# Sharing the dense layer's residual adds between GpSimd and VectorE, with new add counters and a reordered statistics loop

A Trainium2 kernel in raw Bass, reviewed for correctness before it was run.

## The reference

~~~python
import numpy as np
import jax
import jax.numpy as jnp
def _softmax(x, axis=-1):
    return jax.nn.softmax(x, axis=axis)
def _gelu(x):
    return jax.nn.gelu(x, approximate=True)
def _silu(x):
    return jax.nn.silu(x)
def _sigmoid(x):
    return jax.nn.sigmoid(x)
def _layernorm(x, axis=-1, eps=1e-5):
    m = jnp.mean(x, axis=axis, keepdims=True)
    v = jnp.var(x, axis=axis, keepdims=True)
    return (x - m) / jnp.sqrt(v + eps)
def _scatter_add(tgt, idx, src, axis=0):
    return tgt.at[idx].add(src)
def _segment_sum(src, seg, n):
    return jax.ops.segment_sum(src, seg, n)
kernel_name = 'mk_conv_preact_d4_conv_nchw32_7b67e4'
def setup_inputs(seed: int = 0):
    np.random.seed(seed)
    _w = jnp.asarray
    def _rec_inputs():
        import jax
        import jax.numpy as jnp
        _gk = jax.random.key(seed)
        x = -0.0001329 + 0.9999 * jax.random.normal(jax.random.fold_in(_gk, 1), (8, 32, 384, 384), jnp.float32)
        return x
    x = _rec_inputs()
    def _L0_conv_setup():
        import jax, jax.numpy as jnp
        import numpy as np
        from jax import lax
        B, C, H, W = (16, 32, 384, 384)
        NK = 32
        K = 3
        HID = 128
        key = jax.random.key(seed)
        ks = jax.random.split(key, 5)
        x = jax.random.normal(ks[0], (B, C, H, W), dtype=jnp.float32)
        w1 = jax.random.normal(ks[1], (C, HID), dtype=jnp.float32) * (1.0 / np.sqrt(C))
        b1 = jnp.zeros((HID,), dtype=jnp.float32)
        w2 = jax.random.normal(ks[2], (HID, NK * K * K), dtype=jnp.float32) * (1.0 / np.sqrt(HID))
        b2 = jnp.zeros((NK * K * K,), dtype=jnp.float32)
        return {'x': x, 'w1': w1, 'b1': b1, 'w2': w2, 'b2': b2}
    _L0_conv_all = _L0_conv_setup()
    _L0_conv_in = {k: v for k, v in _L0_conv_all.items() if k in ('w1', 'b1', 'w2', 'b2', )}
    del _L0_conv_all
    def _L1_conv_setup():
        import jax, jax.numpy as jnp
        import numpy as np
        from jax import lax
        def ste_sign(t):
            return t + lax.stop_gradient(jnp.sign(t) - t)
        key = jax.random.key(seed)
        kx, kw = jax.random.split(key)
        x = jax.random.normal(kx, (8, 32, 384, 384), dtype=jnp.float32)
        W = jax.random.normal(kw, (32, 32, 3, 3), dtype=jnp.float32)
        return {'x': x, 'W': W}
    _L1_conv_all = _L1_conv_setup()
    _L1_conv_in = {k: v for k, v in _L1_conv_all.items() if k in ('W', )}
    del _L1_conv_all
    def _L2_conv_setup():
        import jax, jax.numpy as jnp
        import numpy as np
        from jax import lax
        B, C, H, W = (16, 32, 384, 384)
        NK = 32
        K = 3
        HID = 128
        key = jax.random.key(seed)
        ks = jax.random.split(key, 5)
        x = jax.random.normal(ks[0], (B, C, H, W), dtype=jnp.float32)
        w1 = jax.random.normal(ks[1], (C, HID), dtype=jnp.float32) * (1.0 / np.sqrt(C))
        b1 = jnp.zeros((HID,), dtype=jnp.float32)
        w2 = jax.random.normal(ks[2], (HID, NK * K * K), dtype=jnp.float32) * (1.0 / np.sqrt(HID))
        b2 = jnp.zeros((NK * K * K,), dtype=jnp.float32)
        return {'x': x, 'w1': w1, 'b1': b1, 'w2': w2, 'b2': b2}
    _L2_conv_all = _L2_conv_setup()
    _L2_conv_in = {k: v for k, v in _L2_conv_all.items() if k in ('w1', 'b1', 'w2', 'b2', )}
    del _L2_conv_all
    def _L3_conv_setup():
        import jax, jax.numpy as jnp
        import numpy as np
        from jax import lax
        B, C, H, W = (16, 32, 384, 384)
        NK = 32
        K = 3
        HID = 128
        key = jax.random.key(seed)
        ks = jax.random.split(key, 5)
        x = jax.random.normal(ks[0], (B, C, H, W), dtype=jnp.float32)
        w1 = jax.random.normal(ks[1], (C, HID), dtype=jnp.float32) * (1.0 / np.sqrt(C))
        b1 = jnp.zeros((HID,), dtype=jnp.float32)
        w2 = jax.random.normal(ks[2], (HID, NK * K * K), dtype=jnp.float32) * (1.0 / np.sqrt(HID))
        b2 = jnp.zeros((NK * K * K,), dtype=jnp.float32)
        return {'x': x, 'w1': w1, 'b1': b1, 'w2': w2, 'b2': b2}
    _L3_conv_all = _L3_conv_setup()
    _L3_conv_in = {k: v for k, v in _L3_conv_all.items() if k in ('w1', 'b1', 'w2', 'b2', )}
    del _L3_conv_all
    return {
        "x": x,
        "L0_conv_w1": _L0_conv_in["w1"],
        "L0_conv_b1": _L0_conv_in["b1"],
        "L0_conv_w2": _L0_conv_in["w2"],
        "L0_conv_b2": _L0_conv_in["b2"],
        "L1_conv_W": _L1_conv_in["W"],
        "L2_conv_w1": _L2_conv_in["w1"],
        "L2_conv_b1": _L2_conv_in["b1"],
        "L2_conv_w2": _L2_conv_in["w2"],
        "L2_conv_b2": _L2_conv_in["b2"],
        "L3_conv_w1": _L3_conv_in["w1"],
        "L3_conv_b1": _L3_conv_in["b1"],
        "L3_conv_w2": _L3_conv_in["w2"],
        "L3_conv_b2": _L3_conv_in["b2"],
    }
def reference(x, L0_conv_w1, L0_conv_b1, L0_conv_w2, L0_conv_b2, L1_conv_W, L2_conv_w1, L2_conv_b1, L2_conv_w2, L2_conv_b2, L3_conv_w1, L3_conv_b1, L3_conv_w2, L3_conv_b2):
    import jax
    import jax.numpy as jnp
    def _L0_conv_ref(x, w1, b1, w2, b2):
        import jax, jax.numpy as jnp
        import numpy as np
        from jax import lax
        B, C, H, W = (16, 32, 384, 384)
        NK = 32
        K = 3
        HID = 128
        b, c, h, w = x.shape
        pooled = x.mean(axis=(2, 3))
        hdn = jax.nn.relu(pooled @ w1 + b1)
        kernels = (hdn @ w2 + b2).reshape(b, NK, K, K)
        xg = x[:, :NK].reshape(1, b * NK, h, w)
        wgt = kernels.reshape(b * NK, 1, K, K)
        pad = K // 2
        out = lax.conv_general_dilated(xg, wgt, window_strides=(1, 1), padding=[(pad, pad), (pad, pad)], feature_group_count=b * NK, dimension_numbers=('NCHW', 'OIHW', 'NCHW'))
        return out.reshape(b, NK, h, w)
    def _L1_conv_ref(x, W):
        import jax, jax.numpy as jnp
        import numpy as np
        from jax import lax
        def ste_sign(t):
            return t + lax.stop_gradient(jnp.sign(t) - t)
        xb = ste_sign(x)
        wb = ste_sign(W)
        out = lax.conv_general_dilated(xb, wb, window_strides=(1, 1), padding=[(1, 1), (1, 1)], dimension_numbers=('NCHW', 'OIHW', 'NCHW'))
        return out
    def _L2_conv_ref(x, w1, b1, w2, b2):
        import jax, jax.numpy as jnp
        import numpy as np
        from jax import lax
        B, C, H, W = (16, 32, 384, 384)
        NK = 32
        K = 3
        HID = 128
        b, c, h, w = x.shape
        pooled = x.mean(axis=(2, 3))
        hdn = jax.nn.relu(pooled @ w1 + b1)
        kernels = (hdn @ w2 + b2).reshape(b, NK, K, K)
        xg = x[:, :NK].reshape(1, b * NK, h, w)
        wgt = kernels.reshape(b * NK, 1, K, K)
        pad = K // 2
        out = lax.conv_general_dilated(xg, wgt, window_strides=(1, 1), padding=[(pad, pad), (pad, pad)], feature_group_count=b * NK, dimension_numbers=('NCHW', 'OIHW', 'NCHW'))
        return out.reshape(b, NK, h, w)
    def _L3_conv_ref(x, w1, b1, w2, b2):
        import jax, jax.numpy as jnp
        import numpy as np
        from jax import lax
        B, C, H, W = (16, 32, 384, 384)
        NK = 32
        K = 3
        HID = 128
        b, c, h, w = x.shape
        pooled = x.mean(axis=(2, 3))
        hdn = jax.nn.relu(pooled @ w1 + b1)
        kernels = (hdn @ w2 + b2).reshape(b, NK, K, K)
        xg = x[:, :NK].reshape(1, b * NK, h, w)
        wgt = kernels.reshape(b * NK, 1, K, K)
        pad = K // 2
        out = lax.conv_general_dilated(xg, wgt, window_strides=(1, 1), padding=[(pad, pad), (pad, pad)], feature_group_count=b * NK, dimension_numbers=('NCHW', 'OIHW', 'NCHW'))
        return out.reshape(b, NK, h, w)
    def _gn(v, G=16, eps=1e-5):
        B_, C_, H_, W_ = v.shape
        g = v.reshape(B_, G, C_ // G, H_, W_)
        m = jnp.mean(g, axis=(2, 3, 4), keepdims=True)
        s = jnp.var(g, axis=(2, 3, 4), keepdims=True)
        return ((g - m) / jnp.sqrt(s + eps)).reshape(v.shape)
    def _ln_c(v, eps=1e-6):
        m = jnp.mean(v, axis=1, keepdims=True)
        s = jnp.var(v, axis=1, keepdims=True)
        return (v - m) / jnp.sqrt(s + eps)
    def _ln_t(v, eps=1e-5):
        m = jnp.mean(v, axis=-1, keepdims=True)
        s = jnp.var(v, axis=-1, keepdims=True)
        return (v - m) / jnp.sqrt(s + eps)
    def _to_tokens(v):
        B_, C_, H_, W_ = v.shape
        return v.reshape(B_, C_, H_ * W_).transpose(0, 2, 1)
    def _from_tokens(t, like):
        B_, C_, H_, W_ = like.shape
        return t.transpose(0, 2, 1).reshape(B_, C_, H_, W_)
    x = x + _L0_conv_ref(_gn(x), L0_conv_w1, L0_conv_b1, L0_conv_w2, L0_conv_b2)
    x = x + _L1_conv_ref(_gn(x), L1_conv_W)
    x = x + _L2_conv_ref(_gn(x), L2_conv_w1, L2_conv_b1, L2_conv_w2, L2_conv_b2)
    x = x + _L3_conv_ref(_gn(x), L3_conv_w1, L3_conv_b1, L3_conv_w2, L3_conv_b2)
    return x
_drawn_inputs = setup_inputs
def setup_inputs(seed=0):
    import zlib
    import numpy as np
    out = dict(_drawn_inputs(seed))
    spreads = {'L0_conv_b1': (0.0, 0.1),
     'L0_conv_b2': (0.0, 0.1),
     'L2_conv_b1': (0.0, 0.736),
     'L2_conv_b2': (0.0, 0.497),
     'L3_conv_b1': (0.0, 0.712),
     'L3_conv_b2': (0.0, 0.469)}
    factors = {'L2_conv_w1': 64.0, 'L2_conv_w2': 4.727, 'L3_conv_w1': 64.0, 'L3_conv_w2': 4.706}
    for name, (base, spread) in spreads.items():
        noise = np.random.default_rng([zlib.crc32(name.encode()), seed]).standard_normal(out[name].shape)
        drawn = base * np.exp(spread * noise) if base else spread * noise
        out[name] = jnp.asarray(drawn.astype(out[name].dtype))
    for name, factor in factors.items():
        out[name] = (out[name] * factor).astype(out[name].dtype)
    return out
~~~

## The kernel before

This version passed the check below.

Parts that the change does not touch are left out, as marked.

~~~python
from contextlib import ExitStack
import numpy as np
import concourse.bass as bass
from concourse import mybir
from concourse.alu_op_type import AluOpType as ALU
ACT = mybir.ActivationFunctionType
AX = mybir.AxisListType
F32 = mybir.dt.float32
F16 = mybir.dt.float16
BF16 = mybir.dt.bfloat16
F8 = mybir.dt.float8e4
U8 = mybir.dt.uint8
B, C, H, W = 8, 32, 384, 384
HID = 128
TAPS = 9
S = 16
R = 8
CH = 1
P = S * CH * R
HV = C // CH
G = H // R
WS = W // S
N = G * WS
THIRDS = 3
KN = N // THIRDS
LAYERS = 4
DENSE = 1
DEPTHWISE = [0, 2, 3]
ND = len(DEPTHWISE)
GN_EPS = 1e-5
PAIRS = C // 2
STEP_MEANS, STEP_VAR, STEP_TAPS = PAIRS - 4, PAIRS - 3, PAIRS - 2
AHEAD_FIRST = 4
AHEAD_ACT = [(AHEAD_FIRST + i, i % 2) for i in range(PAIRS)]
AHEAD_WITH = [2, 6, 9, 13]
AHEAD_DVE = [(AHEAD_FIRST + PAIRS + n, 2) for n in range(len(AHEAD_WITH))]
AHEAD_LATE = [(AHEAD_FIRST + PAIRS + len(AHEAD_WITH) + n, (0, 2, 1)[n % 3]) for n in range(8)]
AHEAD = AHEAD_ACT + AHEAD_DVE + AHEAD_LATE
AHEAD_SLOTS = 3
LATE_WITH = [0, 1, 2, 4, 5, 6, 8, 9]
ARRIVE_WITH = 10
DVE_AHEAD = C - len(AHEAD_ACT)
LOAD_WITH = [g + (3 if 2 * g < AHEAD_FIRST else 7) for g in range(PAIRS)]
BATCH_PAIRS = 2
BATCHES = PAIRS // BATCH_PAIRS
BATCH_CH = 2 * BATCH_PAIRS
HALO_SLOTS = 3
W_CHUNKS = 2
TOP, BOTTOM, LEFT, RIGHT, CORNERS, ONES_ROW = 0, 16, 32, 40, 48, 52
HALF = P // 2
SP_COPIES = 8
POOL_COPIES = 8
SUBS = 32
WINDOWS = 6
WROWS = G // WINDOWS
WN = WROWS * WS
PITCH = WS + 1
PLANE = (WROWS + 2) * PITCH
STAGED = (G + 2) * PITCH
GROUPS = 4
D_SLOTS = 3
D_HALVES = 2
D_CH = C // D_HALVES
A_HALO = 0
A_W = A_HALO + HALO_SLOTS * BATCH_PAIRS * N * 4
A_STAGE = A_W + W_CHUNKS * (BATCH_CH + BATCH_PAIRS) * P * 4
A_END = A_STAGE + 2 * (BATCH_CH * STAGED + 4)
SIGN_BYTES = SUBS * PLANE + 64
A_SIGN = 0
A_DSTAGE = A_SIGN + 2 * SIGN_BYTES
A_D = A_DSTAGE + SUBS * WN * 2
A_DENSE_END = A_D + D_SLOTS * D_CH * WN * 2
ARENA = max(A_END, A_DENSE_END)
STAGE_BYTES = BATCH_CH * STAGED + 4
C_ONES = 0
C_SEL = C_ONES + P
C_OUTSIDE = C_SEL + ND * P
C_INSIDE = C_OUTSIDE + 4
C_DENSE = C_INSIDE + 4
C_MASKS = C_DENSE + 16 * TAPS
C_KEPT = C_DENSE
M_TY, M_TX = 3 * R, 3 * 4
M_BAND = 2 * (M_TY + M_TX) + 1
MASKS = M_BAND + 2 * P
C_ALL = C_MASKS + MASKS
def places():
# ... lines 87 to 89 left out
    for base in (0, HALF):
# ... lines 91 to 96 left out
        for n, at in enumerate(((-1, -1), (-1, S), (R, -1), (R, S))):
            halo[base + CORNERS + n] = at
    return center, halo
def shape_constants():
    center, halo = places()
# ... lines 102 to 105 left out
    def taps_masks(at, place, second):
        first = C_MASKS + second * (M_TY + M_TX)
        ty = np.zeros((3, R), np.float32)
        tx = np.zeros((3, 4), np.float32)
# ... lines 110 to 115 left out
        for j in range(S):
            near[j] = abs(x - j) <= 1
        cst[at, first:first + M_TY] = ty.reshape(-1)
        cst[at, first + M_TY:first + M_TY + M_TX] = tx.reshape(-1)
        cst[at, C_MASKS + M_BAND + second * P:C_MASKS + M_BAND + (second + 1) * P] = near.reshape(-1)
    for p in range(P):
# ... lines 122 to 161 left out
def conv_preact_kernel(nc, x, w1, b1, w2, b2, w_dense, consts, out):
    ctx = ExitStack()
    with ctx:
        def sb(name, shape, dt):
            return ctx.enter_context(nc.sbuf_tensor(name, shape, dt))
        def sem(name):
            return ctx.enter_context(nc.semaphore(name))
# ... lines 169 to 198 left out
        acc = ctx.enter_context(nc.psum_tensor("acc", [P, 8, 512], F32))
        signs = nc.dram_tensor("signs", [P, C, STAGED // 2], F16, kind="Internal").ap()
        dense_out = nc.dram_tensor("dense_out", [WINDOWS, P, C, WN], F16, kind="Internal").ap()
# ... lines 202 to 213 left out
        d_stage = part(A_DSTAGE, SUBS * WN * 2, F16).rearrange("p (u n) -> p u n", u=SUBS)
        d_in = part(A_D, D_SLOTS * D_CH * WN * 2, F16).rearrange("p (k c n) -> p k c n", k=D_SLOTS, c=D_CH)
        raw = dense_stats[:].rearrange("p c w s -> p (c w s)")[:, 0:C * TAPS]
        raw_masks = arena[:, A_STAGE // 4:A_STAGE // 4 + MASKS]
# ... lines 218 to 252 left out
        taps_ready = sem("taps_ready")
        center_ready = sem("center_ready")
        halo_w_ready = sem("halo_w_ready")
        acc_full = [sem(f"acc_full{k}") for k in range(THIRDS)]
        acc_free = [sem(f"acc_free{k}") for k in range(THIRDS)]
        halo_sides = [sem(f"halo_sides{k}") for k in range(HALO_SLOTS)]
        halo_corners = [sem(f"halo_corners{k}") for k in range(HALO_SLOTS)]
        border_done = sem("border_done")
        ring_ready = sem("ring_ready")
        stage_clean = sem("stage_clean")
        sign_half = sem("sign_half")
        neg_sum_ready = sem("neg_sum_ready")
        neg_seen = sem("neg_seen")
        sign_ready = sem("sign_ready")
        sign_out = [sem(f"sign_out{k}") for k in range(2)]
        sign_loaded = [sem(f"sign_loaded{k}") for k in range(2)]
        dense_full = sem("dense_full")
        dense_seen = sem("dense_seen")
        d_written = [sem(f"d_written{k}") for k in range(2)]
        d_loaded = [sem(f"d_loaded{k}") for k in range(D_SLOTS)]
        d_added = sem("d_added")
        d_added_last = sem("d_added_last")
        dve_link = sem("dve_link")
        act_link = sem("act_link")
        pool_link = sem("pool_link")
        LINEAR = [(TOP, S, 7, R, -WS), (BOTTOM, S, 0, R, WS), (LEFT, R, (S - 1) * R, 1, -1), (RIGHT, R, 0, 1, 1)]
        CORNER = [(CORNERS, 1, P - 1, 1, -WS - 1), (CORNERS + 1, 1, R - 1, 1, -WS + 1),
                  (CORNERS + 2, 1, (S - 1) * R, 1, WS - 1), (CORNERS + 3, 1, 0, 1, WS + 1)]
        def copy_halo(eng, kinds, bt, done):
            slot, first = bt % HALO_SLOTS, bt % BATCHES * BATCH_CH
            d = bt // BATCHES
            of = x[d // ND].rearrange("p c g w -> p c (g w)") if d % ND == 0 else y
            for row, n, source, step, move in kinds:
                size = N - abs(move)
                d0, s0 = max(-move, 0), max(move, 0)
                for odd in range(2):
                    at = odd * HALF + row
                    eng.dma_start(
                        halo[at:at + n, slot, :, d0:d0 + size],
                        of[source:source + (n - 1) * step + 1:step, first + odd:first + odd + 3:2, s0:s0 + size])\
                        .then_inc(done[slot], 16)
        def wait_evicted(eng, pairs):
            for k in range(THIRDS):
                eng.wait_ge(acc_free[k], pairs)
        def wait_ahead(eng, s, entry):
            slot = entry[1]
            order = [e for e in AHEAD if e[1] == slot]
            eng.wait_ge(ahead_in[slot], 16 * (s * len(order) + order.index(entry) + 1))
        def load(eng, s, g):
            at = slice(2 * g, 2 * g + 2)
            eng.dma_start(y[:, at, :].rearrange("p c n -> p (c n)"),
                          x[s, :, at].rearrange("p c g w -> p (c g w)")).then_inc(loaded[g], 16)
        def store(eng, s, g):
            wait_evicted(eng, (s * ND + ND - 1) * PAIRS + g + 1)
            at = slice(2 * g, 2 * g + 2)
            eng.dma_start(out[s, :, at].rearrange("p c g w -> p (c g w)"),
                          y[:, at, :].rearrange("p c n -> p (c n)")).then_inc(stored[g], 16)
        def load_next(eng, s, g):
            eng.wait_ge(stored[g], 16 * (s + 1))
            load(eng, s + 1, g)
        def load_ahead(eng, s, entry):
            if s < B - 1:
                c, slot = entry
                order = [e for e in AHEAD if e[1] == slot]
                at = order.index(entry)
                if at > 0 and order[at - 1] in AHEAD_ACT:
                    eng.wait_ge(act_stat, stat_count(act_channels, s, 0) + AHEAD_ACT.index(order[at - 1]) + 1)
                elif at > 0:
                    eng.wait_ge(dve_ahead, s * DVE_AHEAD + (AHEAD_DVE + AHEAD_LATE).index(order[at - 1]) + 1)
                eng.dma_start(ahead[slot], x[s + 1, :, c].rearrange("p g w -> p (g w)")).then_inc(ahead_in[slot], 16)
        def wait_halo_source(eng, bt):
            d, b = bt // BATCHES, bt % BATCHES
            s, li = d // ND, d % ND
            if bt >= HALO_SLOTS:
                eng.wait_ge(acc_full[THIRDS - 1], 2 * BATCH_PAIRS * (bt - HALO_SLOTS + 1))
            if li == 1:
                eng.wait_ge(d_added, (s + 1) * (WINDOWS * D_HALVES - 1))
                eng.wait_ge(d_added_last, s + 1)
                eng.wait_ge(ring_ready, s + 1)
            elif li == 2:
                wait_evicted(eng, (d - 1) * PAIRS + (b + 1) * BATCH_PAIRS)
        block = ctx.enter_context(nc.Block())
        @block.sync
        def _(sp):
            def halos(bt):
                wait_halo_source(sp, bt)
                copy_halo(sp, LINEAR, bt, halo_sides)
            def write_signs(s, b):
                sp.wait_ge(sign_ready, s * PAIRS + (b + 1) * BATCH_PAIRS)
                first = A_STAGE + (b % 2) * STAGE_BYTES
                src = part(first, STAGE_BYTES, F16)[:, 0:BATCH_CH * STAGED // 2]
                for a in range(2):
                    to = signs[a * 64:(a + 1) * 64, b * BATCH_CH:(b + 1) * BATCH_CH, :]
                    sp.dma_start(to.rearrange("(i j) c n -> j i (c n)", j=S), src[a:P:2, :])\
                        .then_inc(sign_out[b % 2], 16)
            def load_signs(s, w):
                done = s * WINDOWS + w
                if w >= 2:
                    sp.wait_ge(dense_full, 4 * GROUPS * (done - 1))
                for a in range(2):
                    for b in range(2):
                        q, p2 = 64 * a + 32 * b, 64 * a + b
                        sp.dma_start(
                            sign_pairs[w % 2][q:q + 32, 0:SUBS * PLANE // 2].rearrange("p (u n) -> p u n", u=SUBS),
                            signs[p2:p2 + 63:2, :, w * WROWS * PITCH // 2:(w * WROWS * PITCH + PLANE) // 2]
                            .rearrange("u c n -> c u n")).then_inc(sign_loaded[w % 2], 16)
            def load_dense(s, w):
                for k in range(2):
                    sp.wait_ge(d_written[k], 64 * (s * WINDOWS + w + 1))
                for half in range(D_HALVES):
                    n = w * D_HALVES + half
                    if n >= D_SLOTS:
                        sp.wait_ge(d_added, s * (WINDOWS * D_HALVES - 1) + n - D_SLOTS + 1)
                    for a in range(2):
                        src = dense_out[w, a * 64:(a + 1) * 64, half * D_CH:(half + 1) * D_CH, :]
                        sp.dma_start(d_in[a:P:2, n % D_SLOTS].rearrange("p c n -> p (c n)"),
                                     src.rearrange("(i j) c n -> j i (c n)", j=S)).then_inc(d_loaded[n % D_SLOTS], 16)
            for g in range(PAIRS):
                load(sp, 0, g)
            sp.wait_ge(cleared, 3)
            for bt in range(HALO_SLOTS):
                halos(bt)
            for s in range(B):
                first = s * ND * BATCHES
                for b in range(BATCHES):
                    if b + HALO_SLOTS < BATCHES:
                        halos(first + b + HALO_SLOTS)
                    write_signs(s, b)
                sp.wait_ge(acc_full[THIRDS - 1], 2 * (s * ND + 1) * PAIRS)
                for k in range(2):
                    sp.wait_ge(sign_out[k], 16 * 2 * (BATCHES // 2) * (s + 1))
                load_signs(s, 0)
                load_signs(s, 1)
                for w in range(WINDOWS):
                    if w + 2 < WINDOWS:
                        load_signs(s, w + 2)
                    load_dense(s, w)
                first += BATCHES
                halos(first)
                load_ahead(sp, s, AHEAD_ACT[0])
                load_ahead(sp, s, AHEAD_ACT[1])
                for b in range(1, HALO_SLOTS):
                    halos(first + b)
                sp.wait_ge(means_ready, s * ND + 2)
                load_ahead(sp, s, AHEAD_DVE[0])
                for b in range(BATCHES):
                    if b < BATCHES - 1:
                        load_ahead(sp, s, AHEAD_ACT[2 * b + 2])
                    if b in (1, 3, 5):
                        load_ahead(sp, s, AHEAD_DVE[b // 2 + 1])
                    halos(first + b + HALO_SLOTS)
                    if b < BATCHES - 1:
                        load_ahead(sp, s, AHEAD_ACT[2 * b + 3])
                    if b == BATCHES - 1:
                        load_ahead(sp, s, AHEAD_LATE[1])
                        load_ahead(sp, s, AHEAD_LATE[0])
                first += BATCHES
                load_ahead(sp, s, AHEAD_LATE[2])
                for b in range(BATCHES):
                    for n in range(AHEAD_SLOTS, len(AHEAD_LATE)):
                        if LATE_WITH[n - AHEAD_SLOTS] // BATCH_PAIRS == b:
                            load_ahead(sp, s, AHEAD_LATE[n])
                    if b + HALO_SLOTS < BATCHES or s < B - 1:
                        halos(first + b + HALO_SLOTS)
            for g in range(PAIRS):
                sp.wait_ge(stored[g], 16 * B)
        @block.gpsimd
        def _(pool):
            nc.gpsimd.memset(arena[:, A_HALO // 4:A_W // 4], 1.0).then_inc(cleared, 1)
            nc.gpsimd.memset(arena[:, A_W // 4:A_STAGE // 4], 0.0).then_inc(cleared, 1)
            nc.gpsimd.memset(b2_sb[:], 0.0).then_inc(cleared, 1)
            pool.wait_ge(cleared, 3)
            links = [0]
            def clean_stage(s):
                pool.wait_ge(act_stat, stat_count(act_channels, s, 0))
                if s > 0:
                    pool.wait_ge(dve_ahead, s * DVE_AHEAD - AHEAD_FIRST)
                nc.gpsimd.memset(arena[:, A_STAGE // 4:(A_STAGE + 2 * STAGE_BYTES) // 4], 0.0).then_inc(stage_clean, 1)
            def corners(bt):
                wait_halo_source(pool, bt)
                copy_halo(pool, CORNER, bt, halo_corners)
            def border(bt):
                d, b = bt // BATCHES, bt % BATCHES
                slot, turn = bt % HALO_SLOTS, bt // HALO_SLOTS + 1
                pool.wait_ge(fill_ready, d + 1)
                pool.wait_ge(halo_sides[slot], 16 * SP_COPIES * turn)
                pool.wait_ge(halo_corners[slot], 16 * POOL_COPIES * turn)
                for kinds in ((0, 1), (2, 3)):
                    for q in range(BATCH_PAIRS):
                        of = halo[:, slot, q]
                        by_patch = of.rearrange("p (g w) -> p g w", w=WS)
                        strips = (of[:, 0:WS], of[:, N - WS:N], by_patch[:, :, 0], by_patch[:, :, WS - 1])
                        for kind in kinds:
                            pair = b * BATCH_PAIRS + q
                            fix = nc.gpsimd.tensor_scalar(
                                strips[kind], strips[kind], cst[:, C_INSIDE + kind:C_INSIDE + kind + 1],
                                fill[:, d % 2, kind, pair:pair + 1], ALU.mult, ALU.add)
                    if kinds[0] == 0:
                        fix.then_inc(pool_link, 1)
                        links[0] += 1
                        pool.wait_ge(pool_link, links[0])
                fix.then_inc(border_done, 1)
            for bt in range(HALO_SLOTS):
                corners(bt)
            clean_stage(0)
            for s in range(B):
                for li in range(ND):
                    first = (s * ND + li) * BATCHES
                    if li == 1:
                        for n in range(WINDOWS * D_HALVES - 1):
                            w, half = n // D_HALVES, n % D_HALVES
                            uses = s * (WINDOWS * D_HALVES // D_SLOTS) + n // D_SLOTS + 1
                            pool.wait_ge(d_loaded[n % D_SLOTS], 16 * 2 * uses)
                            at = y[:, half * D_CH:(half + 1) * D_CH, w * WN:(w + 1) * WN]
                            nc.gpsimd.tensor_tensor(at, d_in[:, n % D_SLOTS], at, ALU.add).then_inc(d_added, 1)
                        for b in range(HALO_SLOTS):
                            corners(first + b)
                    if li == 1 or s == 0 and li == 0:
                        border(first)
                        border(first + 1)
                    else:
                        border(first + 1)
                    follows = li == 1 or li == 2 and s < B - 1
                    for b in range(BATCHES):
                        if b + HALO_SLOTS < BATCHES or follows:
                            corners(first + b + HALO_SLOTS)
                        if li == 2 and s < B - 1 and b == LATE_WITH[-1] // BATCH_PAIRS + 1:
                            clean_stage(s + 1)
                        if b + 2 < BATCHES or b + 2 == BATCHES and follows:
                            border(first + b + 2)
        @block.scalar
        def _(act):
            act.dma_start(cst[:], consts[:, 0:C_KEPT]).then_inc(params_in, 16)
            act.dma_start(raw_masks, consts[:, C_MASKS:C_ALL]).then_inc(params_in, 16)
            act.dma_start(dense_taps, consts[:, C_DENSE:C_MASKS]).then_inc(params_in, 16)
            with nc.allow_non_contiguous_dma(reason="once, 16 KB each"):
# ... lines 489 to 513 left out
            def evict(d, g):
                for k in range(THIRDS):
                    if evictor(d, g, k) == "act":
                        act.wait_ge(acc_full[k], 2 * (d * PAIRS + g + 1))
                        nc.scalar.activation(
                            y[:, 2 * g:2 * g + 2, k * KN:(k + 1) * KN], acc[:, 2 * k:2 * k + 2, 0:KN], ACT.Identity,
                            accum_out=sums[:, g, k:k + 1] if d % ND == 0 else None).then_inc(acc_free[k], 1)
            def pair_signs(s, g):
                act.wait_ge(neg_sum_ready, s * PAIRS + g + 1)
# ... lines 523 to 535 left out
            def dense(s):
                for w in range(WINDOWS):
                    for bi in range(GROUPS):
                        n = (s * WINDOWS + w) * GROUPS + bi
                        half = bi // 2
                        if bi % 2 == 0:
                            act.wait_ge(d_written[half], 64 * (s * WINDOWS + w))
                        for part_ in range(2):
                            act.wait_ge(dense_full, 4 * n + 2 * (part_ + 1))
# ... lines 545 to 548 left out
                        if bi % 2 == 1:
                            act.wait_ge(dense_seen, 2 * (n + 1))
                            for a in range(2):
                                for b in range(2):
                                    q, p2 = 64 * a + 32 * b, 64 * a + b + 32 * half
                                    act.dma_start(
                                        dense_out[w, p2:p2 + 31:2].rearrange("u c n -> c u n"),
                                        d_stage[q:q + 32, half * 16:(half + 1) * 16, :]).then_inc(d_written[half], 16)
                for k in range(2):
                    act.wait_ge(d_written[k], 64 * WINDOWS * (s + 1))
                act.wait_ge(dense_seen, 2 * GROUPS * WINDOWS * (s + 1))
                nc.scalar.activation(arena[:, A_HALO // 4:A_W // 4],
                                     cst[:, 0:1].to_broadcast([P, (A_W - A_HALO) // 4]),
# ... lines 562 to 593 left out
        def _(dve):
            links = [0]
            def link(ins):
                ins.then_inc(dve_link, 1)
                links[0] += 1
                dve.wait_ge(dve_link, links[0])
            term = dense_stats[:].rearrange("p c w s -> p (c w s)")[:, C * TAPS:2 * C * TAPS]
            raw3 = raw.rearrange("p (o t) -> p o t", t=TAPS)
            term3 = term.rearrange("p (o t) -> p o t", t=TAPS)
            dve.wait_ge(params_in, 16 * (3 + 4 * ND))
            nc.vector.tensor_copy(masks[:], raw_masks[:, 0:M_BAND])
            nc.vector.tensor_copy(near[:].rearrange("p k m -> p (k m)"), raw_masks[:, M_BAND:MASKS])\
                .then_inc(masks_ready, 1)
            nc.vector.memset(acc[:, 7, :], 0.0)
            dve.wait_ge(dense_in, 16 * 4)
            link(nc.vector.tensor_scalar(term, raw, 0.0, None, ALU.is_lt))
            link(nc.vector.scalar_tensor_tensor(raw, raw, 0.0, term, ALU.is_gt, ALU.subtract))
# ... lines 611 to 625 left out
            shift_mask = masks[:, M_BAND - 1:M_BAND]
            def turn(of, src, to, n):
                rows = src.rearrange("p c (y x) -> p c y x", x=3)
                for tx in range(3):
                    link(nc.vector.copy_predicated(
                        to, mask[of][1][:, 4 * tx:4 * tx + 4].unsqueeze(1).unsqueeze(1).to_broadcast([P, n, 3, 4]),
                        rows[:, :, :, tx].unsqueeze(3).to_broadcast([P, n, 3, 4])))
            def by_row(of, src, to, n):
                for ty in range(3):
                    link(nc.vector.copy_predicated(
                        to, mask[of][0][:, ty * R:(ty + 1) * R].unsqueeze(1).unsqueeze(1).to_broadcast([P, n, 4, R]),
                        src[:, :, ty, :].unsqueeze(3).to_broadcast([P, n, 4, R])))
            def by_column(of, src, to, n):
                return nc.vector.tensor_tensor(
                    to.rearrange("p c (a b) -> p c a b", a=4),
                    src.rearrange("p c x i -> p c (x i)").unsqueeze(2).to_broadcast([P, n, 4, 4 * R]),
                    mask[of][2].rearrange("p (a b) -> p a b", a=4).unsqueeze(1).to_broadcast([P, n, 4, 4 * R]), ALU.mult)
            def center_weights(d, chunk, parts=1):
                slot = chunk % W_CHUNKS
                before = (d * BATCHES + chunk - W_CHUNKS + 1) * BATCH_PAIRS
                if before > 0:
                    dve.wait_ge(acc_full[THIRDS - 1], 2 * before)
                by_row("c", turned_c[:, chunk * BATCH_CH:(chunk + 1) * BATCH_CH], spread_c, BATCH_CH)
                step = BATCH_CH // parts
# ... lines 650 to 666 left out
            def ahead_stats(s, entry):
                c, slot = entry
                wait_ahead(dve, s, entry)
                channel_stats(c, ahead[slot], dve_ahead)
            by_tap = ps_taps.rearrange("p (c t) -> p c t", t=TAPS)
            def deviations(d):
                li = d % ND
                of = agg_x if li == 0 else agg
                dve.wait_ge(means_ready, d + 1)
                link(nc.vector.tensor_tensor(newton[:], of[:, :, 0], ps_gmean, ALU.subtract))
                link(nc.vector.tensor_tensor(spread[:], newton[:], newton[:], ALU.mult))
                nc.vector.scalar_tensor_tensor(spread[:], of[:, :, 1], 1.0 if li == 2 else 1.0 / N, spread[:],
                                               ALU.mult, ALU.add).then_inc(spread_ready, 1)
                link(nc.vector.tensor_copy(gmean[:], ps_gmean))
                link(nc.vector.scalar_tensor_tensor(pooled[:], ps_half, 2.0, gmean[:], ALU.mult, ALU.subtract))
# ... lines 682 to 684 left out
            def variances(d):
                dve.wait_ge(group_var_ready, d + 1)
                nc.vector.tensor_scalar(var[:], ps_var, 1.0, GN_EPS, ALU.mult, ALU.add).then_inc(var_ready, 1)
            def hidden_layer(d):
                li = d % ND
                dve.wait_ge(std_ready, d + 1)
                link(nc.vector.reciprocal(rstd[:], std[:]))
                link(nc.vector.scalar_tensor_tensor(newton[:], rstd[:], -0.5, rstd[:], ALU.mult, ALU.mult))
# ... lines 693 to 697 left out
                nc.vector.tensor_scalar(hidden[:], hid_sum[:].to_broadcast([HID, P]), b1_sb[:, li:li + 1], 0.0,
                                        ALU.add, ALU.max).then_inc(hidden_ready, 1)
            def turn_centers(chans):
                n = chans.stop - chans.start
                link(nc.vector.tensor_tensor(taps[:, chans], by_tap[:, chans],
# ... lines 703 to 705 left out
            def first_centers(d):
                dve.wait_ge(taps_ready, d + 1)
                turn_centers(slice(0, BATCH_CH))
                center_weights(d, 0, BATCH_PAIRS)
# ... lines 710 to 724 left out
            def evict(d, g):
                li = d % ND
                for k in range(THIRDS):
                    if evictor(d, g, k) == "dve":
                        dve.wait_ge(acc_full[k], 2 * (d * PAIRS + g + 1))
                        at = y[:, 2 * g:2 * g + 2, k * KN:(k + 1) * KN]
                        if li == 0:
                            nc.vector.tensor_scalar(at, acc[:, 2 * k:2 * k + 2, 0:KN], 1.0, None, ALU.mult, ALU.add,
                                                    accum_out=sums[:, g, k:k + 1]).then_inc(acc_free[k], 1)
                        else:
                            nc.vector.tensor_copy(at, acc[:, 2 * k:2 * k + 2, 0:KN]).then_inc(acc_free[k], 1)
            def pair_parts(d, g):
                for k in range(THIRDS):
                    dve.wait_ge(acc_free[k], d * PAIRS + g + 1)
                    for e in range(2):
                        last = nc.vector.bn_stats(pair_stats[:, g % 2, e, k, :], y[:, 2 * g + e, k * KN:(k + 1) * KN])
                return last
            def pair_aggregate(g):
                for e in range(2):
                    last = nc.vector.bn_aggr(agg[:, 2 * g + e, :],
                                             pair_stats[:, g % 2, e].rearrange("p k s -> p (k s)"))
                return last
            def depthwise(d):
                s, li = d // ND, d % ND
# ... lines 749 to 754 left out
                for g in range(PAIRS):
                    chunk = g // BATCH_PAIRS + 1
                    if chunk < BATCHES:
                        if g % BATCH_PAIRS == 0:
                            center_weights(d, chunk)
                        else:
                            halo_weights(chunk)
                    evict(d, g)
# ... lines 763 to 765 left out
                    if li == 1 and s < B - 1 and g in AHEAD_WITH:
                        ahead_stats(s, AHEAD_DVE[AHEAD_WITH.index(g)])
                    if li == 2 and s < B - 1:
                        if g in LATE_WITH:
                            ahead_stats(s, AHEAD_LATE[LATE_WITH.index(g)])
                        elif ARRIVE_WITH <= g < ARRIVE_WITH + AHEAD_FIRST // 2:
                            dve.wait_ge(loaded[g - ARRIVE_WITH], 16 * (s + 2))
                            for c in (2 * (g - ARRIVE_WITH), 2 * (g - ARRIVE_WITH) + 1):
                                channel_stats(c, y[:, c], dve_ahead)
                        if g == STEP_MEANS:
                            deviations(d + 1)
                        if g == STEP_VAR:
                            variances(d + 1)
                            hidden_layer(d + 1)
                        if g == STEP_TAPS:
                            first_centers(d + 1)
                            first_halos()
                if d % ND == 1:
                    link(pair_parts(d, PAIRS - 1))
                    link(pair_aggregate(PAIRS - 1))
                    dve.sem_inc(dve_stat, C)
            def window_stats(w, half):
                for c in range(half * D_CH, (half + 1) * D_CH):
                    last = nc.vector.bn_stats(dense_stats[:, c, w, :], y[:, c, w * WN:(w + 1) * WN])
                return last
            def dense(s):
                adds = WINDOWS * D_HALVES - 1
                for w in range(WINDOWS - 1):
                    for half in range(D_HALVES):
                        dve.wait_ge(d_added, s * adds + w * D_HALVES + half + 1)
                        window_stats(w, half)
                w, n = WINDOWS - 1, WINDOWS * D_HALVES - 1
                dve.wait_ge(d_loaded[n % D_SLOTS], 16 * 2 * (s + 1) * (WINDOWS * D_HALVES // D_SLOTS))
                nc.vector.memset(acc[:, 7, C * TAPS:C * TAPS + (BATCH_CH + BATCH_PAIRS) * 4 * R], 0.0)
                at = y[:, D_CH:C, w * WN:(w + 1) * WN]
                nc.vector.tensor_tensor(at, d_in[:, n % D_SLOTS], at, ALU.add).then_inc(d_added_last, 1)
                dve.wait_ge(d_added_last, s + 1)
                window_stats(w, 1)
                dve.wait_ge(d_added, (s + 1) * adds)
                link(window_stats(w, 0))
                of = dense_stats[:].rearrange("p c w (e k) -> p c (w e) k", k=3)
                means, spreads = of[:, :, :, 1], of[:, :, :, 2]
                mean, spread_of = agg[:, :, 0], agg[:, :, 1]
                link(nc.vector.tensor_reduce(mean, means, AX.X, ALU.add))
                link(nc.vector.tensor_scalar(mean, mean, 1.0 / (2 * WINDOWS), None, ALU.mult))
                link(nc.vector.tensor_tensor(means, means, mean.unsqueeze(2).to_broadcast([P, C, 2 * WINDOWS]),
                                             ALU.subtract))
                link(nc.vector.scalar_tensor_tensor(means, means, float(WN // 2), means, ALU.mult, ALU.mult))
                link(nc.vector.tensor_tensor(spreads, spreads, means, ALU.add))
                link(nc.vector.tensor_reduce(spread_of, spreads, AX.X, ALU.add))
                dve.sem_inc(dve_stat, C)
            for c in dve_channels(0, 0):
                dve.wait_ge(loaded[c // 2], 16)
                channel_stats(c, y[:, c], dve_stat)
            for s in range(B):
                for li in range(ND):
                    if li == 1:
                        dense(s)
                    depthwise(s * ND + li)
        @block.tensor
        def _(pe):
            pe.wait_ge(setup_done, 2)
            def both(src):
                pairs = src.rearrange("p (g e) -> p g e", e=2)
                return [pairs[:, :, e].unsqueeze(2).to_broadcast([P, PAIRS, 2]) for e in range(2)]
            def turn_over(bank, count):
                for _ in range(count):
                    nc.tensor.matmul(acc[:, bank, 0:KN], ones, cst[:, C_SEL:C_SEL + KN], start=True, stop=True)
            def group_sums(to, src):
                for e, cols in enumerate(both(src)):
                    last = nc.tensor.matmul(to, ones, cols, start=e == 0, stop=e == 1)
                return last
            def means(d):
                s, li = d // ND, d % ND
                of = (agg_x if li == 0 else agg)[:, :, 0]
                pe.wait_ge(act_stat, stat_count(act_channels, s, li))
                pe.wait_ge(dve_stat, stat_count(dve_channels, s, li))
# ... lines 843 to 850 left out
            def tap_products(d):
# ... lines 852 to 854 left out
                nc.tensor.matmul(ps_taps, hidden[:], w2_sb[:, li, :], start=False, stop=True).then_inc(taps_ready, 1)
            def sign_sums(s, g, rows, first, last):
                ins = nc.tensor.matmul(ps_sign[:, g, :], ones[rows], sums[rows, g, :], start=first, stop=last)
                ins.then_inc(neg_sum_ready if last else sign_half, 1)
            def sign_wait(s, g):
                wait_evicted(pe, s * ND * PAIRS + g + 1)
                if s * PAIRS + g > 0:
                    pe.wait_ge(neg_seen, s * PAIRS + g)
            def depthwise(d):
                s, li = d // ND, d % ND
                if d == 0 or li > 0:
                    if li == 1:
                        pe.wait_ge(d_added_last, s + 1)
                        turn_over(0, 12)
                    elif li == 2:
# ... lines 870 to 934 left out
                if d % ND == 0:
                    sign_wait(d // ND, PAIRS - 1)
                    sign_sums(d // ND, PAIRS - 1, slice(0, P), True, True)
            def source(w, bi, bj, count, di, dj):
                row, col = bi + di, bj + dj
                up, left = row // GROUPS, col // 8
# ... lines 941 to 943 left out
            def dense(s):
# ... lines 945 to 947 left out
                for w in range(WINDOWS):
                    pe.wait_ge(sign_loaded[w % 2], 64 * (s * (WINDOWS // 2) + w // 2 + 1))
                    for bi in range(GROUPS):
                        n = (s * WINDOWS + w) * GROUPS + bi
# ... lines 952 to 975 left out
def kernel(**inputs):
# ... lines 977 to 988 left out
    aps = {name: nc.dram_tensor(name, a.shape, mybir.dt.from_np(a.dtype), kind="ExternalInput").ap()
           for name, a in arrays.items()}
    out = nc.dram_tensor("out", (B, P, HV, G, WS), F32, kind="ExternalOutput").ap()
# ... lines 992 to 997 left out
~~~

## The change

The dense layer adds twelve half-window tiles from `d_in` into `y` per sample, and GpSimd performed eleven of them. The change moves tiles 7 and 9 to VectorE and splits the last tile between the two engines, so that the chain of adds ends sooner. A new semaphore `d_added_dve` counts VectorE's full adds; the helper `wait_added` translates a tile number into the right wait, and `wait_all_added` waits for all adds of a sample. VectorE's statistics loop takes its own tile first in windows 3 and 4, which gives GpSimd time to finish the other half.

~~~diff
--- before.py
+++ after.py
@@ -60,8 +60,11 @@
 GROUPS = 4
 D_SLOTS = 3
 D_HALVES = 2
 D_CH = C // D_HALVES
+D_LAST = WINDOWS * D_HALVES - 1
+D_BY_DVE = [D_LAST - 4, D_LAST - 2]
+D_BY_POOL = [n for n in range(D_LAST) if n not in D_BY_DVE]
 A_HALO = 0
 A_W = A_HALO + HALO_SLOTS * BATCH_PAIRS * N * 4
 A_STAGE = A_W + W_CHUNKS * (BATCH_CH + BATCH_PAIRS) * P * 4
 A_END = A_STAGE + 2 * (BATCH_CH * STAGED + 4)
@@ -270,8 +273,9 @@
         dense_seen = sem("dense_seen")
         d_written = [sem(f"d_written{k}") for k in range(2)]
         d_loaded = [sem(f"d_loaded{k}") for k in range(D_SLOTS)]
         d_added = sem("d_added")
+        d_added_dve = sem("d_added_dve")
         d_added_last = sem("d_added_last")
         dve_link = sem("dve_link")
         act_link = sem("act_link")
         pool_link = sem("pool_link")
@@ -319,16 +323,30 @@
                     eng.wait_ge(act_stat, stat_count(act_channels, s, 0) + AHEAD_ACT.index(order[at - 1]) + 1)
                 elif at > 0:
                     eng.wait_ge(dve_ahead, s * DVE_AHEAD + (AHEAD_DVE + AHEAD_LATE).index(order[at - 1]) + 1)
                 eng.dma_start(ahead[slot], x[s + 1, :, c].rearrange("p g w -> p (g w)")).then_inc(ahead_in[slot], 16)
+        def wait_added(eng, s, n):
+            if n in D_BY_DVE:
+                eng.wait_ge(d_added_dve, s * len(D_BY_DVE) + D_BY_DVE.index(n) + 1)
+            else:
+                eng.wait_ge(d_added, s * (len(D_BY_POOL) + 1) + D_BY_POOL.index(n) + 1)
+        def wait_all_added(eng, s):
+            eng.wait_ge(d_added, (s + 1) * (len(D_BY_POOL) + 1))
+            eng.wait_ge(d_added_dve, (s + 1) * len(D_BY_DVE))
+            eng.wait_ge(d_added_last, s + 1)
+        def add_dense(n, first, count):
+            w, half = n // D_HALVES, n % D_HALVES
+            at = y[:, half * D_CH + first:half * D_CH + first + count, w * WN:(w + 1) * WN]
+            return at, d_in[:, n % D_SLOTS, first:first + count]
+        def wait_dense_loaded(eng, s, n):
+            eng.wait_ge(d_loaded[n % D_SLOTS], 16 * 2 * (s * (WINDOWS * D_HALVES // D_SLOTS) + n // D_SLOTS + 1))
         def wait_halo_source(eng, bt):
             d, b = bt // BATCHES, bt % BATCHES
             s, li = d // ND, d % ND
             if bt >= HALO_SLOTS:
                 eng.wait_ge(acc_full[THIRDS - 1], 2 * BATCH_PAIRS * (bt - HALO_SLOTS + 1))
             if li == 1:
-                eng.wait_ge(d_added, (s + 1) * (WINDOWS * D_HALVES - 1))
-                eng.wait_ge(d_added_last, s + 1)
+                wait_all_added(eng, s)
                 eng.wait_ge(ring_ready, s + 1)
             elif li == 2:
                 wait_evicted(eng, (d - 1) * PAIRS + (b + 1) * BATCH_PAIRS)
         block = ctx.enter_context(nc.Block())
@@ -361,9 +379,9 @@
                     sp.wait_ge(d_written[k], 64 * (s * WINDOWS + w + 1))
                 for half in range(D_HALVES):
                     n = w * D_HALVES + half
                     if n >= D_SLOTS:
-                        sp.wait_ge(d_added, s * (WINDOWS * D_HALVES - 1) + n - D_SLOTS + 1)
+                        wait_added(sp, s, n - D_SLOTS)
                     for a in range(2):
                         src = dense_out[w, a * 64:(a + 1) * 64, half * D_CH:(half + 1) * D_CH, :]
                         sp.dma_start(d_in[a:P:2, n % D_SLOTS].rearrange("p c n -> p (c n)"),
                                      src.rearrange("(i j) c n -> j i (c n)", j=S)).then_inc(d_loaded[n % D_SLOTS], 16)
@@ -458,14 +476,12 @@
             for s in range(B):
                 for li in range(ND):
                     first = (s * ND + li) * BATCHES
                     if li == 1:
-                        for n in range(WINDOWS * D_HALVES - 1):
-                            w, half = n // D_HALVES, n % D_HALVES
-                            uses = s * (WINDOWS * D_HALVES // D_SLOTS) + n // D_SLOTS + 1
-                            pool.wait_ge(d_loaded[n % D_SLOTS], 16 * 2 * uses)
-                            at = y[:, half * D_CH:(half + 1) * D_CH, w * WN:(w + 1) * WN]
-                            nc.gpsimd.tensor_tensor(at, d_in[:, n % D_SLOTS], at, ALU.add).then_inc(d_added, 1)
+                        for n in D_BY_POOL + [D_LAST]:
+                            wait_dense_loaded(pool, s, n)
+                            to, add = add_dense(n, *((0, D_CH) if n < D_LAST else (D_CH // 2, D_CH // 2)))
+                            nc.gpsimd.tensor_tensor(to, add, to, ALU.add).then_inc(d_added, 1)
                         for b in range(HALO_SLOTS):
                             corners(first + b)
                     if li == 1 or s == 0 and li == 0:
                         border(first)
@@ -783,27 +799,37 @@
                 if d % ND == 1:
                     link(pair_parts(d, PAIRS - 1))
                     link(pair_aggregate(PAIRS - 1))
                     dve.sem_inc(dve_stat, C)
-            def window_stats(w, half):
-                for c in range(half * D_CH, (half + 1) * D_CH):
+            def window_stats(w, chans):
+                for c in chans:
                     last = nc.vector.bn_stats(dense_stats[:, c, w, :], y[:, c, w * WN:(w + 1) * WN])
                 return last
             def dense(s):
-                adds = WINDOWS * D_HALVES - 1
-                for w in range(WINDOWS - 1):
-                    for half in range(D_HALVES):
-                        dve.wait_ge(d_added, s * adds + w * D_HALVES + half + 1)
-                        window_stats(w, half)
-                w, n = WINDOWS - 1, WINDOWS * D_HALVES - 1
-                dve.wait_ge(d_loaded[n % D_SLOTS], 16 * 2 * (s + 1) * (WINDOWS * D_HALVES // D_SLOTS))
+                for n in range(D_LAST - 1):
+                    w, half = n // D_HALVES, n % D_HALVES
+                    if n + 1 in D_BY_DVE:
+                        half = 1
+                        n += 1
+                        wait_dense_loaded(dve, s, n)
+                        to, add = add_dense(n, 0, D_CH)
+                        nc.vector.tensor_tensor(to, add, to, ALU.add).then_inc(d_added_dve, 1)
+                    elif n in D_BY_DVE:
+                        half = 0
+                        n -= 1
+                    wait_added(dve, s, n)
+                    window_stats(w, range(half * D_CH, (half + 1) * D_CH))
+                w = WINDOWS - 1
                 nc.vector.memset(acc[:, 7, C * TAPS:C * TAPS + (BATCH_CH + BATCH_PAIRS) * 4 * R], 0.0)
-                at = y[:, D_CH:C, w * WN:(w + 1) * WN]
-                nc.vector.tensor_tensor(at, d_in[:, n % D_SLOTS], at, ALU.add).then_inc(d_added_last, 1)
+                wait_dense_loaded(dve, s, D_LAST)
+                to, add = add_dense(D_LAST, 0, D_CH // 2)
+                nc.vector.tensor_tensor(to, add, to, ALU.add).then_inc(d_added_last, 1)
                 dve.wait_ge(d_added_last, s + 1)
-                window_stats(w, 1)
-                dve.wait_ge(d_added, (s + 1) * adds)
-                link(window_stats(w, 0))
+                window_stats(w, range(D_CH, D_CH + D_CH // 2))
+                wait_added(dve, s, D_LAST - 1)
+                window_stats(w, range(D_CH))
+                wait_all_added(dve, s)
+                link(window_stats(w, range(D_CH + D_CH // 2, C)))
                 of = dense_stats[:].rearrange("p c w (e k) -> p c (w e) k", k=3)
                 means, spreads = of[:, :, :, 1], of[:, :, :, 2]
                 mean, spread_of = agg[:, :, 0], agg[:, :, 1]
                 link(nc.vector.tensor_reduce(mean, means, AX.X, ALU.add))
~~~

## The check

The check is the build for the chip, then a run in the instruction-level simulator with its race detector on. The run must end, and the outputs must be finite and agree with the reference within bounds. The ways it can end:

A. it passes
B. a data race: two accesses to the same memory (SBUF, PSUM or DRAM) that nothing orders, a PSUM bank conflict among them
C. a semaphore race: a wait that different increments can meet, or an increment or clear that is not ordered with a wait and can change what the wait sees
D. deadlock or hang: instructions wait on each other for ever, whether the build finds the cycle, the simulator stops, or the run times out
E. NaN or inf turns up in an output or on the way
F. wrong values: finite, but they differ from the reference by more than the check allows
G. a read of memory that was never written or still holds another tile's data, or an access out of bounds
H. the build refuses the kernel: no space, an operand or instruction that the hardware rules do not allow, or a check of the builder such as low-precision accumulation
I. the chip stops the program with an error

## The review, before the run

**Constants.** `D_LAST` is 11, `D_BY_DVE` is [7, 9], and `D_BY_POOL` is [0..6, 8, 10]. Per sample `d_added` rises by 10 (nine full tiles plus GpSimd's part of tile 11), `d_added_dve` by 2 and `d_added_last` by 1. `wait_added` and `wait_all_added` use these strides. The shown waiters on the old stride of 11 were converted.

**`d_in` slots.** Tile n uses slot n % 3. SP loads tile n only after `wait_added(sp, s, n - D_SLOTS)`, so load 10 waits for VectorE's tile 7 and load 11 for GpSimd's tile 8. Tiles 9, 10 and 11 have no later load in the sample. Before the next sample, `halos(first)` for layer 1 runs `wait_all_added(sp, s)`. Each load adds 32 to `d_loaded`, four loads per slot per sample, which matches `wait_dense_loaded`. Safe.

**Deadlock.** Load 7 needs add 4, and load 9 needs add 6. VectorE's add 7 needs load 7, and GpSimd's add 10 needs load 10, hence add 7. No cycle.

**VectorE loop.** Trips 0 to 5 are plain. Trip 6 adds and reads tile 7, and trip 7 reads tile 6. Trip 8 adds and reads tile 9, and trip 9 reads tile 8. The tail covers channels 16–23, 0–15 and 24–31 of window 5. Every `dense_stats` entry is written once. Each add has a wait before its statistics.

**`y` regions.** Tile 11 splits into channels 16–23 (VectorE) and 24–31 (GpSimd), which are disjoint. Earlier evictions into `y` are ordered through signs, dense output and `d_loaded`.

**Arena overlay.** `d_in` starts at byte 28416 and overlaps the weights and staging. Later VectorE, GpSimd and SP writers all pass `wait_all_added` first. Safe.

**Least trusted: the memset of PSUM bank 7.** The line is `nc.vector.memset(acc[:, 7, C * TAPS:C * TAPS + (BATCH_CH + BATCH_PAIRS) * 4 * R], 0.0)`, columns 288 to 479. Before the change it followed the wait for tile 11's load. SP issues that load only after `sp.wait_ge(d_written[k], 64 * (s * WINDOWS + w + 1))` with w = 5. So TensorE had written, and ScalarE had read, every dense result.

Now the memset stands before `wait_dense_loaded(dve, s, D_LAST)`. VectorE's newest waits are the load of tile 9 and the add of tile 8, both of window 4. They imply `d_written` through window 4 only. SP's last `load_signs` wait, for w = 5, reaches `dense_full` only through window 3. Nothing VectorE has observed covers window 5's matmuls or ScalarE's evacuation of them.

Whether dense uses bank 7 is in omitted lines, but the evidence is strong. The whole bank is zeroed once at setup, and this slice is zeroed again for every sample. The size 6 × 4 × R matches four channels and two pairs of `spread_c`-style targets for `copy_predicated`. Its masks are constant, so the background needs zeroing again only if something overwrites it. Each dense group has 8 blocks of 192 columns, two per bank, so four banks; two buffers take all eight. With 384 columns used, dense would also overlap columns 288 to 383 directly.

So VectorE's write is unordered against TensorE's writes and ScalarE's reads of bank 7 in window 5. The Trainium skill, "PSUM — Partial Sum Buffer", says that two engines on one bank and quadrant at once collide even at disjoint columns. If the memset lands early, window 5 leaves nonzero background in the tap weights. The later `d_added_last` and `wait_all_added` waits come too late.

**Numerics.** The operands and the addition are unchanged.

Chances: A 9%, B 80%, C 2%, D 2%, E 1%, F 4%, G 1%, H 0.5%, I 0.5%.

Forecast: B.

## The result

The version failed with a data race.

~~~text
PsumBankConflict: PSUM bank conflict (core 0): DVE WRITE(acc) and the earlier PE WRITE(acc) both use PSUM bank 7, partitions 0-31, and nothing orders them: the earlier instruction is PE instruction #1766 and engine DVE is only synchronized with PE instructions through #1526. Two engines may not access one 2048-byte PSUM bank within the same 32-partition quadrant at the same time, reads included and whether or not their bytes overlap (here partitions 0-127 on PE and 0-127 on DVE): the bank is one single-ported RAM per partition and the hardware does not arbitrate. On trn2 the NEFF runs to completion and NRT reports TRAINIUM_NC_ERROR_TYPE_PSUM_COLLISION (NRT_EXEC_COMPLETED_WITH_ERR, code 1004), a colliding read can return corrupted data and a colliding Activation or DVE write is mostly dropped; measured for every pairing of a PE write, an Activation read or write and a DVE read or write in one block, clean across quadrants and across banks. Order the two with a semaphore wait, or put them on different banks. (neuron-cc's scheduler fences such pairs, in a pass concourse does not run; Tile serializes the accesses to each PSUM bank.)
Prior Instruction I-25251 :  PE Matmult out=[dt.float32@acc_set+3584:[[4096, 128], [1, 384]]] in=[dt.float8e4@arena_set+15589:[[46848, 128], [250, 2], [25, 8], [1, 24]], dt.float8e4@wd_center_set:[[128, 128], [1, 128]]] start_tensor_calc=False stop_tensor_calc=True tile_size=(128, 128) tile_position=(0, 0)  update:S[dense_full]++1
Current Instruction I-14063 : DVE Memset out=[dt.float32@acc_set+3872:[[4096, 128], [1, 192]]] mode=Const constant=0 
~~~

## The repair

A later version passed the same check. Against the failing version:

~~~diff
--- before.py
+++ after.py
@@ -813,20 +813,20 @@
                         wait_dense_loaded(dve, s, n)
                         to, add = add_dense(n, 0, D_CH)
                         nc.vector.tensor_tensor(to, add, to, ALU.add).then_inc(d_added_dve, 1)
                     elif n in D_BY_DVE:
                         half = 0
                         n -= 1
                     wait_added(dve, s, n)
                     window_stats(w, range(half * D_CH, (half + 1) * D_CH))
                 w = WINDOWS - 1
+                wait_dense_loaded(dve, s, D_LAST)
                 nc.vector.memset(acc[:, 7, C * TAPS:C * TAPS + (BATCH_CH + BATCH_PAIRS) * 4 * R], 0.0)
-                wait_dense_loaded(dve, s, D_LAST)
                 to, add = add_dense(D_LAST, 0, D_CH // 2)
                 nc.vector.tensor_tensor(to, add, to, ALU.add).then_inc(d_added_last, 1)
                 dve.wait_ge(d_added_last, s + 1)
                 window_stats(w, range(D_CH, D_CH + D_CH // 2))
                 wait_added(dve, s, D_LAST - 1)
                 window_stats(w, range(D_CH))
                 wait_all_added(dve, s)
                 link(window_stats(w, range(D_CH + D_CH // 2, C)))
                 of = dense_stats[:].rearrange("p c w (e k) -> p c (w e) k", k=3)
~~~

## Why

**The fault.** The change put VectorE's clearing of a slice of PSUM bank 7 in front of the wait that had ordered it. The failing version reads:

`nc.vector.memset(acc[:, 7, C * TAPS:C * TAPS + (BATCH_CH + BATCH_PAIRS) * 4 * R], 0.0)`
`wait_dense_loaded(dve, s, D_LAST)`

The version before had `dve.wait_ge(d_loaded[n % D_SLOTS], ...)` for tile 11 first and the memset after it. That wait looks as if it only protects `d_in`, but it was also the only thing that separated the memset from the dense layer's last matmuls.

**What the wait carried.** In window 5 the chain runs as follows.
- TensorE's matmuls raise `dense_full`.
- ScalarE waits for it, fills `d_stage`, and issues the DMAs that raise `d_written`, 64 per half and window.
- SP waits with `sp.wait_ge(d_written[k], 64 * (s * WINDOWS + w + 1))` for both k, and only then loads tiles 10 and 11.
- Tile 11's load raises `d_loaded[2]` to 128 × (s + 1), since each of the slot's four loads per sample adds 32.

A VectorE instruction behind that value is therefore behind every dense matmul of the sample.

**What VectorE knew without it.** The statistics loop has ten trips, n = 0 to 9. Trip 8 waits for the load of tile 9, and trip 9 waits for GpSimd's add of tile 8. Both tiles belong to window 4, so `d_written` is implied through window 4 only. SP's sign load for window 5 waits for `dense_full` only through window 3. Window 5's matmuls are uncovered when the memset issues.

**The message.** Each partition of `acc` holds 8 × 512 words, so bank 7 starts at word 3584. The prior PE instruction writes 384 words from 3584 and updates `dense_full`, so it is a dense matmul. The memset writes 192 words from 3872, which is 3584 + 288, or columns 288 to 479. Columns 288 to 383 are hit by both, so this is more than a shared bank: 96 columns per partition are written by two engines. The tool says VectorE is synchronized with PE "through #1526" while the matmul is #1766. That agrees with knowledge that stops one window short.

**The repair.** It moves one line: `wait_dense_loaded(dve, s, D_LAST)` now stands before the memset. That restores the chain above for TensorE's writes, and for ScalarE's reads as far as the shown waits tell. It cures the fault, because the order is enforced by semaphore values that can only be reached after window 5's dense matmuls have raised `dense_full`. Nothing is hidden from the checker.

The add that follows needed the same wait and still has it. The rest of the change stayed as it was and passed: the split of tiles 7, 9 and 11, `d_added_dve`, the helpers and the new order of the statistics.

**Not settled.** The message does not name the sample. The matmul's window follows from the waits, not from the tool text. The run stopped at the PE pair, so a conflict with ScalarE's reads of bank 7 was never reported. How PE instruction numbers divide over windows lies in omitted lines.

## On a chip

Yes, it can do harm, depending on timing. The Trainium skill, "PSUM — Partial Sum Buffer", says that such a collision is not arbitrated, ends the run with status 1004 and mostly drops the VectorE write, and the tool message says the same. Even without a collision in time, the code lets window 5's matmul land after the clearing and leave dense sums in columns 288 to 383; the effect on the output was not run.

## The review in hindsight

The forecast was right, and the deciding step was to ask what VectorE had observed at the memset's new place: "VectorE's newest waits are the load of tile 9 and the add of tile 8, both of window 4. They imply `d_written` through window 4 only." Following the old wait back through SP to `d_written` showed that a wait for `d_in` data had also been ordering a PSUM bank.

Dense's use of bank 7 lay in omitted lines. The review inferred it from eight blocks of 192 columns, two to a bank and double buffered, and from the slice being cleared again for every sample. The tool's operand, 384 words from word 3584, confirmed both the bank and the predicted overlap of columns 288 to 383.

The review also named ScalarE's reads as unordered; no run reported that pair. No real flaw shows in the part that decided the forecast.

## What to carry to other kernels

When a wait is moved or replaced, list every instruction that stood behind it, not only the one whose operand it names. A wait on a DMA's semaphore can carry, through the issuing engine's own waits, the order for an unrelated PSUM bank. For each PSUM access, name the last wait on that engine that implies every other engine is done with the bank, and work out with numbers which trip it reaches. Disjoint columns of one bank and quadrant are no excuse, because the rule is per bank and quadrant, not per address.
